# A change to a kernel

A Trainium2 kernel in raw Bass for eight cores. Each change is traced through the code before it is run; then its result is given, and at the end why.

## The inputs

From the reference program:

~~~python
kernel_name = 'mk_cond_resid_d2_seqx_r2_cf0125'
_drawn_inputs = setup_inputs
def setup_inputs(seed: int=0):
    np.random.seed(seed)
    _w = jnp.asarray
    def _rec_inputs():
        import jax
        import jax.numpy as jnp
        _rk = jax.random.key(seed)
        x = -7.109e-05 + 0.9999 * jax.random.normal(jax.random.fold_in(_rk, 1), (128, 128, 1024), jnp.float32)
        _lenS = 128 - jax.random.randint(jax.random.fold_in(_rk, 7), (128,), 0, max(1, 128 // 4) + 1, jnp.int32)
        _lenS2 = 128 - jax.random.randint(jax.random.fold_in(_rk, 8), (128,), 0, max(1, 128 // 4) + 1, jnp.int32)
        itok_B_0_7 = jax.random.randint(jax.random.fold_in(_rk, 11), (128,), 0, 8, jnp.int32)
        itok_B_0_6 = jax.random.randint(jax.random.fold_in(_rk, 12), (128,), 0, 7, jnp.int32)
        return (x, itok_B_0_7, itok_B_0_6)
    x, itok_B_0_7, itok_B_0_6 = _rec_inputs()
    def _L0_cond_setup():
        import jax, jax.numpy as jnp
        import numpy as np
        B, C, D, T, N_SUBJECTS = (128, 128, 128, 1024, 8)
        key = jax.random.key(seed)
        kx, ks, kw = jax.random.split(key, 3)
        x = jax.random.normal(kx, (B, C, T), dtype=jnp.float32)
        subjects = jax.random.randint(ks, (B,), 0, N_SUBJECTS, dtype=jnp.int64)
        weights = jax.random.normal(kw, (N_SUBJECTS, C, D), dtype=jnp.float32) * (1.0 / C ** 0.5)
        return {'x': x, 'subjects': subjects, 'weights': weights}
    _L0_cond_all = _L0_cond_setup()
    _L0_cond_in = {k: v for k, v in _L0_cond_all.items() if k in ('weights',)}
    del _L0_cond_all
    def _L1_cond_setup():
        import jax, jax.numpy as jnp
        import numpy as np
        B, T, D_IN, D_OUT = (16, 1024, 1024, 1024)
        N_ADAPTERS, RANK = (8, 16)
        key = jax.random.key(seed)
        k_x, k_w, k_a, k_b, k_s, k_idx = jax.random.split(key, 6)
        x = jax.random.normal(k_x, (B, T, D_IN), dtype=jnp.float32)
        W = jax.random.normal(k_w, (D_OUT, D_IN), dtype=jnp.float32) * (1.0 / np.sqrt(D_IN))
        A = jax.random.normal(k_a, (N_ADAPTERS, RANK, D_IN), dtype=jnp.float32) * 0.02
        Bm = jax.random.normal(k_b, (N_ADAPTERS, D_OUT, RANK), dtype=jnp.float32) * 0.02
        scalings = jnp.ones((N_ADAPTERS,), dtype=jnp.float32)
        adapter_idx = jax.random.randint(k_idx, (B,), 0, N_ADAPTERS, dtype=jnp.int32)
        return {'x': x, 'W': W, 'A': A, 'Bm': Bm, 'scalings': scalings, 'adapter_idx': adapter_idx}
    _L1_cond_all = _L1_cond_setup()
    _L1_cond_in = {k: v for k, v in _L1_cond_all.items() if k in ('W', 'A', 'Bm', 'scalings')}
    del _L1_cond_all
    return {'x': x, 'itok_B_0_7': itok_B_0_7, 'itok_B_0_6': itok_B_0_6, 'L0_cond_weights': _L0_cond_in['weights'], 'L1_cond_W': _L1_cond_in['W'], 'L1_cond_A': _L1_cond_in['A'], 'L1_cond_Bm': _L1_cond_in['Bm'], 'L1_cond_scalings': _L1_cond_in['scalings']}
def setup_inputs(seed=0):
    import zlib
    import numpy as np
    out = dict(_drawn_inputs(seed))
    spreads = {'L1_cond_scalings': (1.0, 0.2)}
    factors = {}
    for name, (base, spread) in spreads.items():
        noise = np.random.default_rng([zlib.crc32(name.encode()), seed]).standard_normal(out[name].shape)
        drawn = base * np.exp(spread * noise) if base else spread * noise
        out[name] = jnp.asarray(drawn.astype(out[name].dtype))
    for name, factor in factors.items():
        out[name] = (out[name] * factor).astype(out[name].dtype)
    return out
~~~

## The kernel

This version passes the check below. Parts that the changes do not touch are left out, as marked.

~~~python
from contextlib import ExitStack
import concourse.bass as bass
from concourse import mybir
ALU = mybir.AluOpType
ACT = mybir.ActivationFunctionType
F32 = mybir.dt.float32
F32R = mybir.dt.float32r
I32 = mybir.dt.int32
CORES = 8
P = 128
BANK = 512
LEFT_RING = 5
U_RING = 3
Z_RING = 2
WARM_UP = 13
# ... lines 16 to 34 stand in the diff
FIRST_BLOCKS = ["C11", "C21", "C12", "C22"]
U_BLOCKS = ["C11", "C22", "C21", "C12"]
SAMPLE_OF = {"C11": 0, "C12": 0, "C21": 1, "C22": 1}
HALF_OF = {"C11": 1, "C12": 0, "C21": 1, "C22": 0}
def cond_resid_kernel(nc, x, tokens, w0, wt, a_rows, b_rows, out):
    PAIRS, _, _, KH, C = x.shape
    HALF = BANK
# ... lines 42 to 44 left out
    RANK = a_rows.shape[1] // KT
    QUAD = 2 * RANK
    O = 2 * HALF
    PIECE = HALF // 2
    COPIES = P // QUAD
    SPARE = QUAD + PIECE
    AHEAD = LEFT_RING - 1
    HK = KH // 2
# ... lines 53 to 55 left out
    def turn(g):
        return g - D + 1
    def lefts(p, g):
        return g + 1 if p in FIRST_LEFTS else turn(g)
    def plain_done(g, p, name):
        return PLAIN * g + [q[:2] for q in DIRECT[g]].index((p, name)) + 1
# ... lines 62 to 65 left out
    with ExitStack() as ctx:
        def sb(name, shape, dt=F32, scope=ctx):
            return scope.enter_context(nc.sbuf_tensor(name, shape, dt))
        def sem(name):
            return ctx.enter_context(nc.semaphore(name))
        def sems(name, keys):
            return {k: sem(f"{name}_{k}") for k in keys}
        m_quad = sb("m_quad", [P, RANKED, KH, QUAD + HALF], F32R)
        m_hi = sb("m_hi", [P, len(PRODUCTS) - RANKED, KH, HALF], F32R)
        m_lo = sb("m_lo", [P, len(PRODUCTS), KH, HALF], F32R)
# ... lines 76 to 85 left out
        r_hi = sb("r_hi", [P, COPIES, QUAD], F32R)
        r_lo = sb("r_lo", [P, COPIES, QUAD], F32R)
        r_sum = sb("r_sum", [P, 2, QUAD])
# ... lines 89 to 92 left out
        with ExitStack() as prep:
            m_raw = sb("m_raw", [P, len(BLOCKS_M), KH, HALF], F32, prep)
        z_out = sb("z_out", [P, Z_RING, HALF])
        u_rest = sb("u_rest", [P, U_RING - 1, 2, HALF], F32R)
# ... lines 97 to 102 stand in the diff
        g_landed, a_landed = sem("g_landed"), sem("a_landed")
        b_landed = [sem(f"b_landed{s}") for s in range(2)]
        z_stored = [sem(f"z_stored{i}") for i in range(Z_RING)]
        z_first_stored = [sem(f"z_first_stored{i}") for i in range(Z_RING)]
        ident_ready = sem("ident_ready")
        rows_ready = sem("rows_ready")
        m_biased = sems("m_biased", ["B12", "B21"])
# ... lines 110 to 112 left out
        a_started = sem("a_started")
        first_done = sem("first_done")
# ... lines 115 to 120 left out
        c_summed = sems("c_summed", ["C12", "C21", "C22"])
        u_hi_ready = sems("u_hi_ready", U_BLOCKS)
        u_lo_ready = sems("u_lo_ready", U_BLOCKS)
        z_done = sems("z_done", U_BLOCKS)
        z_copied = sems("z_copied", U_BLOCKS)
        g_biased, g_hi_ready, g_lo_ready = sem("g_biased"), sem("g_hi_ready"), sem("g_lo_ready")
        a_differed = sem("a_differed")
        quad_hi_ready = [sem(f"quad_hi_ready{i}") for i in range(2)]
        quad_lo_ready = [sem(f"quad_lo_ready{i}") for i in range(2)]
        first_quad_hi_ready, first_quad_lo_ready = sem("first_quad_hi_ready"), sem("first_quad_lo_ready")
# ... lines 131 to 136 stand in the diff
        stack_hi_ready = [sem(f"stack_hi_ready{s}") for s in range(2)]
        stack_lo_ready = [sem(f"stack_lo_ready{s}") for s in range(2)]
        def acc_data(n):
            return acc[n][:, :, QUAD:QUAD + PIECE]
        def by_piece(ap):
            return ap.rearrange("p (b c) -> p b c", b=2)
# ... lines 143 to 149 stand in the diff
            i = PRODUCTS.index("P4" if p == "B12" else p)
            hi = m_quad[:, i, :, QUAD:QUAD + HALF] if i < RANKED else m_hi[:, i - RANKED, :, :]
            return hi, m_lo[:, i, :, :]
        def quad_columns(first, last, start):
            flat = a_raw[:, :, :].rearrange("p s (k r) -> p (s k) r", r=RANK)
            n = (last - first) * KH
# ... lines 156 to 165 stand in the diff
            return {"S1": s_sum[:, 0, :], "S2": s_sum[:, 1, :], "S3": x_block("A21"), "S4": s_sum[:, 1, :]}.get(
                LEFT[p], x_block(LEFT[p]) if LEFT[p] in BLOCKS_X else None)
        def m_block(name, h):
            return m_raw[:, BLOCKS_M.index(name), h * HK:(h + 1) * HK, :]
# ... lines 170 to 176 stand in the diff
        TABLE_SUM = {"P5": "T1", "P6": "T2", "P7": "T3", "P4": "T4"}
        TABLE_OF = {"B11": "P1", "B21": "P2", "B12": "B12", "B22": "P3"}
        def wait_over(eng, name):
# ... lines 180 to 182 left out
            eng.wait_ge(t_ready["T4" if name == "B22" else "T2"], 2)
        def u_index(name, g):
            return u_seq.index((g, name))
        def u_part(name, g, part):
            m = u_index(name, g)
# ... lines 188 to 193 stand in the diff
        def z_place(m):
            if m < len(FIRST_BLOCKS):
# ... lines 196 to 205 left out
        def wait_left_free(eng, n):
            if n >= LEFT_RING:
# ... lines 208 to 210 left out
                else:
                    eng.wait_ge(first_done, plain_done(g, p, {"P1": "B12", "P7": "B12", "P2": "B22", "P4": "B22"}[p]))
        def wait_table_source(eng, p, h):
            if p in TABLE_SUM:
                eng.wait_ge(t_ready[TABLE_SUM[p]], h + 1)
            elif TABLE_SOURCE[p] in m_biased:
                eng.wait_ge(m_biased[TABLE_SOURCE[p]], pieces(p)[h][1])
            else:
# ... lines 219 to 225 stand in the diff
                wait_over(eng, ("B11", "B12")[i - U_RING - 1])
        block = ctx.enter_context(nc.Block())
        @block.sync
        def _(sp):
            def load_x(name, g):
                if g:
                    p = {"A11": "P1", "A12": "P2", "A21": "P7", "A22": "P4"}[name]
                    sp.wait_ge(left_hi_ready[p], g)
                    sp.wait_ge(left_lo_ready[p], g)
                    if g > D:
                        sp.wait_ge(sum_ready[{"A11": "S3", "A12": "S4", "A21": "S3", "A22": "S1"}[name]], turn(g - 1))
                sp.dma_start(x_block(name), x[g, BLOCKS_X.index(name)].rearrange("p k c -> p (k c)")).then_inc(x_landed[name], 16)
            def load_m(name, h):
                i, j = int(name[1]) - 1, int(name[2]) - 1
                a, b = PIECES[name][h]
                sp.dma_start(m_piece(name, h), wt[i, j, a // HK, :, a % HK * HALF:(a % HK + b - a) * HALF].rearrange("p (k c) -> p k c", k=b - a))\
                  .then_inc(m_landed[name][h], 16)
            def store_z(name, g):
                m = u_index(name, g)
                sp.wait_ge(z_copied[name], g + 1)
                sp.dma_start(out[2 * g + SAMPLE_OF[name], :, HALF_OF[name] * HALF:(HALF_OF[name] + 1) * HALF],
                             z_place(m)).then_inc((z_first_stored if m < len(FIRST_BLOCKS) else z_stored)[m % Z_RING], 16)
            load_x("A11", 0)
# ... lines 249 to 274 stand in the diff
                load_x(name, 3)
            store_z("C22", 1)
            store_z("C11", 2)
# ... lines 278 to 290 left out
        def _(pool):
# ... lines 292 to 294 left out
            def gather_a(g):
                if g:
# ... lines 297 to 307 stand in the diff
                if g:
                    pool.wait_ge(g_hi_ready, g)
# ... lines 310 to 326 left out
            def bias_m(name, h):
                pool.wait_ge(m_landed[name][h], 16)
                for k in range(*PIECES[name][h]):
                    tile = m_raw[:, BLOCKS_M.index(name), k, k * P:(k + 1) * P]
                    nc.gpsimd.tensor_tensor(tile, tile, ident[:, :], ALU.add).then_inc(m_biased[name], 1)
            def make_sum(name, g):
# ... lines 333 to 352 left out
                nc.gpsimd.tensor_tensor(to, ins[0], ins[1], op).then_inc(sum_ready[name], 1)
# ... lines 354 to 357 left out
            pool.wait_ge(rows_ready, 3)
            pool.wait_ge(ident_ready, 2)
# ... lines 360 to 369 stand in the diff
            gather_g(1)
            bias_g(1)
# ... lines 372 to 395 left out
        def _(act):
            def split_left(n):
                if n < len(seq):
                    g, p = seq[n]
                    wait_left_source(act, n)
                    wait_left_free(act, n)
                    nc.scalar.copy(left_hi[:, n % LEFT_RING, :, :].rearrange("p k c -> p (k c)"), left_source(p))\
                      .then_inc(left_hi_ready[p], 1)
            def split_table(p, parts=None):
# ... lines 405 to 411 stand in the diff
                    at = slice(*pieces(p)[i])
                    nc.scalar.copy(table(p)[0][:, at, :], m_raw[:, BLOCKS_M.index(TABLE_SOURCE[p]), at, :]).then_inc(table_hi[p], 1)
            def save_p1(g):
                act.wait_ge(product_done["P1"], turn(g))
                if g > D:
                    act.wait_ge(u_lo_ready["C21"], g)
                else:
                    wait_over(act, "B12")
                nc.scalar.copy(by_piece(chain[:, 0, :]), acc_data("c")).then_inc(p1_saved, 1)
            def split_u(name, g):
                if g < D:
# ... lines 423 to 428 stand in the diff
                    source = acc_data("c")
                else:
                    act.wait_ge(c_summed[name], turn(g))
                    source = by_piece(chain[:, {"C21": 0, "C12": 1, "C22": 2}[name], :])
                wait_u_free(act, name, g)
                nc.scalar.copy(by_piece(u_part(name, g, 0)), source).then_inc(u_hi_ready[name], 1)
            def split_piece(c):
                wait_u_free(act, "C12", PAIRS - 1)
                act.wait_ge(c_summed["C12"], turn(PAIRS - 1) + c)
                nc.scalar.copy(by_piece(u_part("C12", PAIRS - 1, 0))[:, c, :], by_piece(chain[:, 1, :])[:, c, :])\
# ... lines 439 to 456 stand in the diff
                act.wait_ge(g_biased, g + 1)
                if g >= 2:
                    act.wait_ge(z_done["C12" if g - 2 >= D else "C22"], g - 1)
                nc.scalar.copy(g_now[:, g % 2, :, 0, :], g_raw[:, :, :]).then_inc(g_hi_ready, 1)
            def split_b(s, g):
                act.wait_ge(b_landed[s], 16 * (g + 1))
                if g:
                    act.wait_ge(z_done[before_last(s, g - 1)], g)
                nc.scalar.activation(b_now[:, s, :], b_raw[:, s, 0:O], ACT.Copy, scale=b_raw[:, s, O:O + 1]).then_inc(b_hi_ready[s], 1)
            def split_r(s, g):
                if s == 0:
                    if g >= D:
# ... lines 469 to 475 stand in the diff
                if g + s:
                    act.wait_ge(r_mixed[1 - s], g + s)
                nc.scalar.copy(r_hi[:, :, :], source.unsqueeze(1).to_broadcast([P, COPIES, QUAD])).then_inc(r_hi_ready[s], 1)
            def fill_stack(s, g):
                act.wait_ge(r_mixed[s], g + 1)
                if g:
                    act.wait_ge(z_done[before_last(s, g - 1)], g)
                nc.scalar.copy(stack[:, s, :], r_mix_bank(s, g)).then_inc(stack_hi_ready[s], 1)
            def copy_z(name, g):
# ... lines 485 to 490 left out
                elif m >= len(FIRST_BLOCKS):
                    act.wait_ge(z_stored[m % Z_RING], 16 * ((m - len(FIRST_BLOCKS)) // Z_RING))
# ... lines 493 to 495 left out
            act.dma_start(ids[:, :], tokens).then_inc(ids_landed, 16)
            def first_pair():
# ... lines 498 to 559 stand in the diff
                save_p1(g)
                if g > D:
# ... lines 562 to 567 stand in the diff
                copy_z("C22", g - 1)
                if g > D:
                    copy_z("C21", g - 1)
# ... lines 571 to 606 left out
        def _(dve):
            def split_left(n):
                if n < len(seq):
                    g, p = seq[n]
                    wait_left_source(dve, n)
                    wait_left_free(dve, n)
                    dve.wait_ge(left_hi_ready[p], lefts(p, g))
                    nc.vector.tensor_tensor(left_lo[:, n % LEFT_RING, :, :].rearrange("p k c -> p (k c)"), left_source(p),
                                            left_hi[:, n % LEFT_RING, :, :].rearrange("p k c -> p (k c)"), ALU.subtract)\
                      .then_inc(left_lo_ready[p], 1)
# ... lines 617 to 632 left out
            def split_table(p, h):
                wait_table_source(dve, p, h)
                dve.wait_ge(table_hi[p], h + 1)
                at = slice(*pieces(p)[h])
                hi, lo = [t[:, at, :] for t in table(p)]
                nc.vector.tensor_tensor(lo, m_raw[:, BLOCKS_M.index(TABLE_SOURCE[p]), at, :], hi, ALU.subtract).then_inc(table_lo[p], 1)
# ... lines 639 to 655 left out
            def split_u(name, g):
# ... lines 657 to 660 left out
                if g < D or name == "C11":
                    source = acc_data(DIRECT_ACCUMULATOR[g][name] if g < D else "c")
                else:
                    source = by_piece(chain[:, {"C21": 0, "C12": 1, "C22": 2}[name], :])
# ... lines 665 to 675 stand in the diff
                dve.wait_ge(g_hi_ready, g + 1)
                nc.vector.tensor_tensor(g_now[:, g % 2, :, 1, :], g_raw[:, :, :], g_now[:, g % 2, :, 0, :], ALU.subtract)\
                  .then_inc(g_lo_ready, 1)
            def split_b(s, g):
                dve.wait_ge(b_hi_ready[s], g + 1)
                low = b_now[P // 2:P, s, :]
                nc.vector.scalar_tensor_tensor(low, b_raw[P // 2:P, s, 0:O], b_raw[P // 2:P, s, O:O + 1], low, ALU.mult, ALU.subtract)\
# ... lines 683 to 697 stand in the diff
                dve.wait_ge(r_lo_ready[1], g)
# ... lines 699 to 705 stand in the diff
                dve.wait_ge(stack_hi_ready[s], g + 1)
                for q in range(1, COPIES, 2):
                    part = stack[q * QUAD:(q + 1) * QUAD, s, :]
                    nc.vector.tensor_tensor(part, r_mix_bank(s, g)[q * QUAD:(q + 1) * QUAD, :], part, ALU.subtract)\
                      .then_inc(stack_lo_ready[s], 1)
# ... lines 711 to 728 left out
            def first_pair():
                split_left(0)
# ... lines 731 to 793 stand in the diff
                split_table("P4", 0)
                split_quads(1, 2)
                split_table("P4", 1)
# ... lines 797 to 847 left out
        def _(pe):
# ... lines 849 to 860 left out
            def multiply(to, n, i, p, ranked_from, starts, made=False, before=None):
                hi, lo = table(p)
                for k in range(KH):
# ... lines 864 to 868 left out
                    for part, side in ((left_hi, hi), (left_hi, lo), (left_lo, hi)):
                        for b in range(2):
                            if k >= ranked_from and b == 0 and side is hi:
                                at = slice(0 if part is left_hi else RANK, QUAD + PIECE)
# ... lines 873 to 875 left out
                            done = mm(cols, part[:, n % LEFT_RING, k, :], rhs,
                                      start=starts and k == 0 and part is left_hi and side is hi,
                                      stop=k == KH - 1 and part is left_lo, skip_group_check=True)
                return done
# ... lines 880 to 936 stand in the diff
                    pe.wait_ge(r_lo_ready[0], g)
                if p == "P2":
                    pe.wait_ge(p1_saved, turn(g))
                if p == "P6":
                    pe.wait_ge(stack_lo_ready[1], COPIES // 2 * g)
                    pe.wait_ge(r_summed, g)
# ... lines 943 to 955 left out
                if p == "P3":
                    pe.wait_ge(c_summed["C22"], turn(g))
                    pe.wait_ge(r_part_saved, turn(g))
# ... lines 959 to 963 left out
            def mix_r(s, g):
# ... lines 965 to 983 stand in the diff
                    before_g, before = u_seq[i - 2]
                    pe.wait_ge(z_copied[before], before_g + 1)
                for c in range(pieces):
                    cols = slice(c * HALF // pieces, (c + 1) * HALF // pieces)
                    pe.wait_ge(u_hi_ready[name], g + 1 + c)
                    pe.wait_ge(u_lo_ready[name], g + 1 + c)
# ... lines 990 to 992 left out
            def add_rank(name, g):
                s, bank, h = SAMPLE_OF[name], z_bank(u_index(name, g)), HALF_OF[name]
                pe.wait_ge(stack_lo_ready[s], COPIES // 2 * (g + 1))
                pe.wait_ge(b_lo_ready[s], g + 1)
                mm(bank, stack[:, s, :], b_now[:, s, h * HALF:(h + 1) * HALF], start=False, stop=True,
                   skip_group_check=True).then_inc(z_done[name], 1)
            def open_clock():
                pe.wait_ge(ident_ready, 2)
                for _ in range(WARM_UP):
# ... lines 1002 to 1043 stand in the diff
                if g > D:
                    mix_u("C21", g - 1)
# ... lines 1046 to 1069 left out
def kernel(x, itok_B_0_7, itok_B_0_6, L0_cond_weights, L1_cond_W, L1_cond_A, L1_cond_Bm, L1_cond_scalings):
# ... lines 1071 to 1076 left out
    NB, C, T = x.shape
    NA, RANK, _ = A.shape
# ... lines 1079 to 1102 left out
~~~

## The check

Each version is built for the chip and then run in the instruction-level simulator with its race detector on. The run must end, and the outputs must be finite and agree with the reference within bounds. A version can fail by a data race, a semaphore race, a deadlock, NaN or inf, wrong values, a read of memory that it has not written, or a refusal by the build. The simulator fills memory that was never written with NaN and refuses most reads of bytes that still belong to an earlier tile. The race detector takes semaphore waits and drains, with what follows from them, as order. Queue order serves between TensorE's matmuls and transposes, except in the row-tile case below; on another engine it does not order a compute instruction's write after an earlier compute instruction's read, whatever the distance. It also counts as data races, when nothing orders them, two engines on one PSUM bank and 32-partition quadrant, reads included; two matmuls from different row tiles of one tiling mode into one bank and quadrant; and two Pool instructions in which different Q7 cores both read or both write the same 16 partitions, the cores being counted from each operand's start partition. A wait on an engine's compute instruction covers its earlier compute instructions. Most reads of SBUF or PSUM bytes last written under another tensor's name are refused, padding included.

## Change 1, to the kernel above

~~~diff
--- before.py
+++ after.py
@@ -16,19 +16,19 @@
 PITCH = 256
 BLOCKS_X = ["A11", "A12", "A21", "A22"]
 BLOCKS_M = ["B11", "B12", "B22", "B21"]
-PIECES = {"B11": [(0, 1), (1, 2), (2, 3), (3, 4)], "B21": [(0, 1), (1, 2), (2, 3), (3, 4)], "B12": [(0, 2), (2, 4)], "B22": [(0, 2), (2, 4)]}
+PIECES = {"B11": [(0, 1), (1, 2), (2, 3), (3, 4)], "B12": [(0, 1), (1, 2), (2, 3), (3, 4)], "B21": [(0, 2), (2, 4)], "B22": [(0, 2), (2, 4)]}
 PRODUCTS = ["P1", "P2", "P5", "P4", "P6", "P7", "P3"]
 RANKED = 4
 LEFT = {"P1": "A11", "P2": "A12", "P3": "S4", "P4": "A22", "P5": "S1", "P6": "S2", "P7": "S3"}
 ACCUMULATOR = {"P6": "a", "P7": "a", "P4": "a", "P5": "b", "P3": "b", "P1": "c", "P2": "c"}
 ORDER = ["P1", "P2", "P6", "P5", "P7", "P4", "P3"]
-DIRECT = [[("P1", "B11", "b"), ("P7", "B11", "c"), ("P2", "B21", "b"), ("P4", "B21", "c"),
-           ("P1", "B12", "a"), ("P2", "B22", "a"), ("P7", "B12", "b"), ("P4", "B22", "b")],
-          [("P1", "B11", "c"), ("P2", "B21", "c"), ("P7", "B11", "a"), ("P4", "B21", "a"),
+DIRECT = [[("P1", "B11", "b"), ("P7", "B11", "c"), ("P1", "B12", "a"), ("P7", "B12", "z"),
+           ("P2", "B21", "b"), ("P2", "B22", "a"), ("P4", "B21", "c"), ("P4", "B22", "z")],
+          [("P1", "B11", "b"), ("P2", "B21", "b"), ("P7", "B11", "a"), ("P4", "B21", "a"),
            ("P1", "B12", "c"), ("P2", "B22", "c"), ("P7", "B12", "b"), ("P4", "B22", "b")]]
 DIRECT_LEFTS = [["P1", "P7", "P2", "P4"], ["P1", "P2", "P7", "P4"]]
 FIRST_LEFTS = ["P1", "P2", "P7", "P4"]
-DIRECT_ACCUMULATOR = [{"C11": "b", "C21": "c", "C12": "a", "C22": "b"}, {"C11": "c", "C21": "a", "C12": "c", "C22": "b"}]
+DIRECT_ACCUMULATOR = [{"C11": "b", "C21": "c", "C12": "a", "C22": "z"}, {"C11": "b", "C21": "a", "C12": "c", "C22": "b"}]
 DIRECT_LAST = {"C11": ("P2", "B21"), "C21": ("P4", "B21"), "C12": ("P2", "B22"), "C22": ("P4", "B22")}
 D = len(DIRECT)
 PLAIN = len(DIRECT[0])
@@ -97,6 +97,7 @@
         chain = sb("chain", [P, 3, HALF])
         acc = {n: ctx.enter_context(nc.psum_tensor(f"acc_{n}", [P, 2, BANK], F32)) for n in "abc"}
         z_ps = ctx.enter_context(nc.psum_tensor("z_ps", [P, 2, BANK], F32))
+        acc["z"] = z_ps
         ids_landed = sem("ids_landed")
         m_landed = {b: [sem(f"{b}_landed{h}") for h in range(len(PIECES[b]))] for b in BLOCKS_M}
         x_landed = sems("x_landed", BLOCKS_X)
@@ -131,6 +132,7 @@
         b_hi_ready = [sem(f"b_hi_ready{s}") for s in range(2)]
         b_lo_ready = [sem(f"b_lo_ready{s}") for s in range(2)]
         r_part_saved, r_summed = sem("r_part_saved"), sem("r_summed")
+        first_r_part_saved = sem("first_r_part_saved")
         r_hi_ready = [sem(f"r_hi_ready{s}") for s in range(2)]
         r_lo_ready = [sem(f"r_lo_ready{s}") for s in range(2)]
         r_mixed = [sem(f"r_mixed{s}") for s in range(2)]
@@ -143,7 +145,9 @@
         def acc_rank(n):
             return acc[n][:, 0, 0:QUAD]
         def r_mix_bank(s, g):
-            return acc["ca"[s]][:, 0, SPARE:SPARE + P] if g else z_ps[:, s, 0:P]
+            if g < D:
+                return acc[DIRECT_ACCUMULATOR[g][("C11", "C21")[s]]][:, 0, SPARE:SPARE + P]
+            return acc["ca"[s]][:, 0, SPARE:SPARE + P]
         def before_last(s, g):
             return "C12" if s == 0 else "C21" if g >= D else "C22"
         def table(p):
@@ -156,10 +160,14 @@
             return m_quad[:, first:last, :, 0:QUAD].rearrange("p o k r -> p (o k) r"), flat[:, start * KH:start * KH + n, :]
         def quads(group, g):
             if g == 0:
-                return quad_columns(0, 4, 0)
+                return quad_columns(0, 2, 0) if group == 0 else quad_columns(3, 4, 2)
             return quad_columns(0, 3, 0) if group == 0 else quad_columns(3, 4, 3)
         def first_quads(i):
             return quad_columns(i, i + 1, 2 + i)
+        def quads_made(group, g):
+            return g + 1 if group == 0 else 1 if g == 0 else turn(g) + 1
+        def first_quads_made(i, g):
+            return g * (i + 1) + 1
         def x_block(name):
             return x_in[:, BLOCKS_X.index(name), :]
         def left_source(p):
@@ -170,7 +178,7 @@
         def m_piece(name, i):
             return m_raw[:, BLOCKS_M.index(name), slice(*PIECES[name][i]), :]
         def pieces(p):
-            return PIECES[{"P1": "B11", "P2": "B21"}.get(p, "B12")]
+            return PIECES[{"P1": "B11", "B12": "B12"}.get(p, "B22")]
         def parts_up_to(p, k):
             return [a <= k for a, _ in pieces(p)].count(True)
         TABLE_SOURCE = {"P1": "B11", "P2": "B21", "B12": "B12", "P3": "B22", "P5": "B11", "P7": "B12", "P6": "B22", "P4": "B21"}
@@ -188,6 +196,8 @@
             i = m % U_RING
             if 0 < m < U_RING:
                 return m_hi[:, PRODUCTS.index("P6") - RANKED, 2 * (m - 1) + part, :]
+            if m == U_RING:
+                return m_lo[:, PRODUCTS.index("P6"), part, :]
             return u_first[:, part, :] if i == 0 else u_rest[:, i - 1, part, :]
         def z_bank(m):
             return z_ps[:, m % 2, :] if m < len(u_seq) - 1 else acc["c"][:, 1, :]
@@ -219,7 +229,7 @@
                 eng.wait_ge(m_landed[TABLE_SOURCE[p]][h], 16)
         def wait_u_free(eng, name, g):
             i = u_index(name, g)
-            if i >= U_RING:
+            if i > U_RING:
                 before_g, before = u_seq[i - U_RING]
                 eng.wait_ge(z_done[before], before_g + 1)
             if U_RING < i < 2 * U_RING:
@@ -249,26 +259,22 @@
             for h in range(4):
                 load_m("B11", h)
             load_x("A21", 0)
+            load_m("B12", 0)
+            load_m("B12", 1)
+            sp.wait_ge(a_started, 2)
+            load_m("B12", 2)
+            load_m("B12", 3)
             load_x("A12", 0)
             load_m("B21", 0)
             load_m("B21", 1)
-            sp.wait_ge(a_started, 2)
-            load_m("B21", 2)
-            load_m("B21", 3)
+            load_m("B22", 0)
+            load_m("B22", 1)
             load_x("A22", 0)
-            for name in ("B12", "B22"):
-                for h in range(2):
-                    load_m(name, h)
-            for name in ("A11", "A12", "A21", "A22"):
-                load_x(name, 1)
-            store_z("C11", 0)
-            store_z("C21", 0)
-            load_x("A11", 2)
-            load_x("A12", 2)
-            store_z("C12", 0)
-            load_x("A21", 2)
-            store_z("C22", 0)
-            load_x("A22", 2)
+            for g in (1, 2):
+                for name in ("A11", "A12", "A21", "A22"):
+                    load_x(name, g)
+            for name in FIRST_BLOCKS:
+                store_z(name, 0)
             for name in FIRST_BLOCKS[:3]:
                 store_z(name, 1)
             for name in ("A11", "A21", "A12", "A22"):
@@ -297,11 +303,13 @@
                     pool.wait_ge(quad_hi_ready[0], g)
                     pool.wait_ge(quad_lo_ready[0], g)
                     if g > D:
-                        pool.wait_ge(quad_hi_ready[1], turn(g - 1))
-                        pool.wait_ge(quad_lo_ready[1], turn(g - 1))
-                    elif g == D:
-                        pool.wait_ge(first_quad_hi_ready, 2)
-                        pool.wait_ge(first_quad_lo_ready, 2)
+                        pool.wait_ge(quad_hi_ready[1], turn(g - 1) + 1)
+                        pool.wait_ge(quad_lo_ready[1], turn(g - 1) + 1)
+                    else:
+                        pool.wait_ge(quad_hi_ready[1], 1)
+                        pool.wait_ge(quad_lo_ready[1], 1)
+                        pool.wait_ge(first_quad_hi_ready, 1 if g == 1 else 3)
+                        pool.wait_ge(first_quad_lo_ready, 1 if g == 1 else 3)
                 for s in range(2):
                     gather(a_raw[:, s, :], a_rows, 1, 2 * g + s, a_landed, a_started)
             def gather_g(g):
@@ -360,10 +368,10 @@
             gather_a(0)
             gather_g(0)
             for i in range(4):
-                bias_m("B21", i)
+                bias_m("B12", i)
+            bias_m("B21", 0)
+            bias_m("B21", 1)
             bias_g(0)
-            bias_m("B12", 0)
-            bias_m("B12", 1)
             gather_b(0, 0)
             gather_b(1, 0)
             gather_a(1)
@@ -405,7 +413,7 @@
                 if p == "P4":
                     act.wait_ge(first_done, plain_done(D - 1, "P7", "B12"))
                 if p == "P6":
-                    for m in range(1, U_RING):
+                    for m in range(1, U_RING + 1):
                         act.wait_ge(z_done[FIRST_BLOCKS[m]], 1)
                 for i in parts or range(len(pieces(p))):
                     wait_table_source(act, p, i)
@@ -423,6 +431,8 @@
                     act.wait_ge(first_done, block_done(g, name))
                     if name == "C21":
                         act.wait_ge(r_summed, g + 1)
+                    if (g, name) == (0, "C22"):
+                        act.wait_ge(first_r_part_saved, 1)
                     source = acc_data(DIRECT_ACCUMULATOR[g][name])
                 elif name == "C11":
                     act.wait_ge(product_done["P2"], turn(g))
@@ -439,18 +449,18 @@
                   .then_inc(u_hi_ready["C12"], 1)
             def split_quads(group, g):
                 if 1 <= g <= D and group == 0:
-                    act.wait_ge(first_done, PLAIN * (g - 1) + len(FIRST_LEFTS))
+                    act.wait_ge(first_done, max(plain_done(g - 1, *DIRECT_LAST[c]) for c in ("C11", "C21")))
                 elif g > D:
                     for p in (("P1", "P2", "P5"), ("P4",))[group]:
                         act.wait_ge(product_done[p], turn(g - 1))
-                if group == 0:
+                if group == 0 or g == 0:
                     act.wait_ge(a_landed, 32 * (g + 1))
                 else:
                     act.wait_ge(a_differed, turn(g))
                 cols, raw = quads(group, g)
                 nc.scalar.copy(cols[:, :, RANK:QUAD], raw).then_inc(quad_hi_ready[group], 1)
-            def split_first_quads(i):
-                act.wait_ge(first_done, plain_done(1, ("P1", "P2")[i], ("B11", "B21")[i]))
+            def split_first_quads(i, g):
+                act.wait_ge(first_done, plain_done(g, ("P1", "P2")[i], ("B11", "B21")[i]))
                 cols, raw = first_quads(i)
                 nc.scalar.copy(cols[:, :, RANK:QUAD], raw).then_inc(first_quad_hi_ready, 1)
             def split_g(g):
@@ -469,7 +479,7 @@
                         act.wait_ge(product_done["P2"], turn(g))
                     else:
                         act.wait_ge(first_done, block_done(g, "C11"))
-                    source = acc_rank("c" if g else "b")
+                    source = acc_rank(DIRECT_ACCUMULATOR[g]["C11"] if g < D else "c")
                 else:
                     act.wait_ge(r_summed, g + 1)
                     source = r_sum[:, 1, :]
@@ -498,62 +508,63 @@
                 split_left(0)
                 split_table("P1")
                 split_left(1)
+                split_table("B12", (0, 1))
+                split_quads(0, 0)
+                split_quads(1, 0)
+                split_table("B12", (2, 3))
                 split_left(2)
-                split_quads(0, 0)
                 split_table("P2")
+                split_table("P5", (0,))
+                split_table("P3")
                 split_left(3)
-                split_table("B12", (0,))
                 split_g(0)
                 split_u("C11", 0)
                 split_r(0, 0)
-                split_table("B12", (1,))
-                split_table("P3")
+                split_first_quads(1, 0)
+                split_table("P5", (1,))
+                split_u("C12", 0)
+                fill_stack(0, 0)
+                split_left(4)
+                split_b(0, 0)
+                split_quads(0, 1)
                 split_r(1, 0)
-                fill_stack(0, 0)
                 split_u("C21", 0)
-                split_b(0, 0)
+                split_left(5)
+                split_u("C22", 0)
                 fill_stack(1, 0)
-                split_left(4)
-                split_quads(0, 1)
-                split_left(5)
-                split_table("P5")
-                split_u("C12", 0)
                 split_b(1, 0)
                 split_g(1)
-                copy_z("C11", 0)
                 split_left(6)
                 split_table("P7", (0,))
-                copy_z("C21", 0)
-                split_u("C22", 0)
+                split_first_quads(0, 1)
+                split_left(7)
                 split_table("P7", (1,))
-                split_left(7)
             def second_pair():
-                split_first_quads(0)
-                copy_z("C12", 0)
-                split_table("P6", (0,))
-                split_first_quads(1)
+                split_first_quads(1, 1)
                 split_u("C11", 1)
                 split_r(0, 1)
+                copy_z("C11", 0)
+                copy_z("C21", 0)
+                fill_stack(0, 1)
+                copy_z("C12", 0)
+                split_r(1, 1)
+                split_u("C21", 1)
+                split_b(0, 1)
+                split_quads(0, 2)
+                split_left(8)
                 copy_z("C22", 0)
-                split_table("P6", (1,))
-                split_b(0, 1)
-                split_left(8)
-                fill_stack(0, 1)
-                split_u("C21", 1)
-                split_r(1, 1)
-                split_quads(0, 2)
+                split_g(2)
+                split_left(9)
+                fill_stack(1, 1)
                 split_b(1, 1)
-                split_left(9)
+                split_table("P6")
+                split_u("C12", 1)
                 copy_z("C11", 1)
-                fill_stack(1, 1)
-                split_g(2)
-                split_u("C12", 1)
                 split_left(10)
                 copy_z("C21", 1)
                 split_left(11)
                 split_table("P4")
                 split_quads(1, 2)
-                copy_z("C12", 1)
                 split_u("C22", 1)
             def pair_start(g):
                 n = base(g) + AHEAD
@@ -562,6 +573,8 @@
                     fill_stack(1, g - 1)
                     split_u("C12", g - 1)
                 split_left(n)
+                if g == D:
+                    copy_z("C12", g - 1)
                 split_left(n + 1)
                 split_u("C11", g)
                 split_r(0, g)
@@ -665,11 +678,11 @@
                 nc.vector.tensor_tensor(by_piece(u_part(name, g, 1)), source, by_piece(u_part(name, g, 0)), ALU.subtract)\
                   .then_inc(u_lo_ready[name], 1)
             def split_quads(group, g):
-                dve.wait_ge(quad_hi_ready[group], turn(g) if group else g + 1)
+                dve.wait_ge(quad_hi_ready[group], quads_made(group, g))
                 cols, raw = quads(group, g)
                 nc.vector.tensor_tensor(cols[:, :, 0:RANK], raw, cols[:, :, RANK:QUAD], ALU.subtract).then_inc(quad_lo_ready[group], 1)
-            def split_first_quads(i):
-                dve.wait_ge(first_quad_hi_ready, i + 1)
+            def split_first_quads(i, g):
+                dve.wait_ge(first_quad_hi_ready, first_quads_made(i, g))
                 cols, raw = first_quads(i)
                 nc.vector.tensor_tensor(cols[:, :, 0:RANK], raw, cols[:, :, RANK:QUAD], ALU.subtract).then_inc(first_quad_lo_ready, 1)
             def split_g(g):
@@ -683,15 +696,20 @@
                   .then_inc(b_lo_ready[s], 1)
             def save_r_part(g):
                 dve.wait_ge(product_done["P5"], turn(g))
-                if g > D:
-                    dve.wait_ge(r_summed, g)
+                dve.wait_ge(r_summed, g if g > D else 1)
                 nc.vector.tensor_copy(r_sum[:, 0, :], acc_rank("b")).then_inc(r_part_saved, 1)
+            def save_first_r_part():
+                dve.wait_ge(first_done, plain_done(0, "P7", "B12"))
+                nc.vector.tensor_copy(r_sum[:, 0, :], acc_rank("z")).then_inc(first_r_part_saved, 1)
             def sum_r(g):
                 if g < D:
                     dve.wait_ge(first_done, block_done(g, "C21"))
                     if g:
                         dve.wait_ge(r_lo_ready[1], g)
-                    nc.vector.tensor_copy(r_sum[:, 1, :], acc_rank(DIRECT_ACCUMULATOR[g]["C21"])).then_inc(r_summed, 1)
+                        nc.vector.tensor_copy(r_sum[:, 1, :], acc_rank(DIRECT_ACCUMULATOR[g]["C21"])).then_inc(r_summed, 1)
+                    else:
+                        dve.wait_ge(first_r_part_saved, 1)
+                        nc.vector.tensor_tensor(r_sum[:, 1, :], acc_rank("c"), r_sum[:, 0, :], ALU.add).then_inc(r_summed, 1)
                     return
                 dve.wait_ge(product_done["P4"], turn(g))
                 dve.wait_ge(r_part_saved, turn(g))
@@ -699,7 +717,7 @@
                 nc.vector.tensor_tensor(r_sum[:, 1, :], acc_rank("a"), r_sum[:, 0, :], ALU.add).then_inc(r_summed, 1)
             def split_r(s, g):
                 dve.wait_ge(r_hi_ready[s], g + 1)
-                source = acc_rank("c" if g else "b") if s == 0 else r_sum[:, 1, :]
+                source = acc_rank(DIRECT_ACCUMULATOR[g]["C11"] if g < D else "c") if s == 0 else r_sum[:, 1, :]
                 nc.vector.tensor_tensor(r_lo[:, :, :], source.unsqueeze(1).to_broadcast([P, COPIES, QUAD]), r_hi[:, :, :],
                                         ALU.subtract).then_inc(r_lo_ready[s], 1)
             def fill_stack(s, g):
@@ -731,63 +749,68 @@
                 for i in range(4):
                     split_table("P1", i)
                 split_left(1)
+                split_table("B12", 0)
+                split_table("B12", 1)
+                split_quads(0, 0)
+                split_quads(1, 0)
+                split_table("B12", 2)
+                split_table("B12", 3)
                 split_left(2)
-                split_quads(0, 0)
-                for i in range(4):
-                    split_table("P2", i)
+                make_t("T1", 0)
+                split_table("P2", 0)
+                split_table("P2", 1)
+                split_table("P5", 0)
+                split_table("P3", 0)
+                split_table("P3", 1)
                 split_left(3)
-                split_table("B12", 0)
+                save_first_r_part()
                 split_g(0)
                 split_u("C11", 0)
                 split_r(0, 0)
-                split_table("B12", 1)
-                make_t("T1", 0)
-                split_table("P3", 0)
+                split_first_quads(1, 0)
+                make_t("T1", 1)
+                split_table("P5", 1)
+                split_u("C12", 0)
+                fill_stack(0, 0)
+                split_left(4)
+                split_b(0, 0)
                 sum_r(0)
-                split_table("P3", 1)
+                split_quads(0, 1)
                 split_r(1, 0)
-                fill_stack(0, 0)
                 split_u("C21", 0)
-                make_t("T1", 1)
+                split_left(5)
+                make_t("T3", 0)
+                split_u("C22", 0)
                 fill_stack(1, 0)
-                split_b(0, 0)
-                split_left(4)
-                split_quads(0, 1)
-                split_u("C12", 0)
-                make_t("T3", 0)
+                make_t("T2", 0)
                 split_b(1, 0)
-                split_left(5)
-                split_table("P5", 0)
-                split_table("P5", 1)
+                split_g(1)
                 split_left(6)
-                make_t("T2", 0)
-                split_u("C22", 0)
                 make_t("T3", 1)
                 make_t("T2", 1)
-                split_g(1)
+                split_first_quads(0, 1)
+                split_left(7)
                 split_table("P7", 0)
-                split_left(7)
             def second_pair():
-                split_first_quads(0)
-                split_table("P7", 1)
-                split_first_quads(1)
-                split_table("P6", 0)
+                split_first_quads(1, 1)
                 split_u("C11", 1)
                 split_r(0, 1)
-                split_b(0, 1)
-                split_table("P6", 1)
+                split_table("P7", 1)
                 fill_stack(0, 1)
-                split_left(8)
                 make_t("T4", 0)
                 sum_r(1)
+                split_r(1, 1)
                 split_u("C21", 1)
-                split_r(1, 1)
+                split_b(0, 1)
                 split_quads(0, 2)
-                split_b(1, 1)
-                make_t("T4", 1)
+                split_left(8)
+                split_g(2)
                 split_left(9)
                 fill_stack(1, 1)
-                split_g(2)
+                split_b(1, 1)
+                split_table("P6", 0)
+                make_t("T4", 1)
+                split_table("P6", 1)
                 split_u("C12", 1)
                 split_left(10)
                 split_left(11)
@@ -880,57 +903,55 @@
             def rank_only(to, left, slot):
                 for k in range(KH):
                     for part, at in ((left_hi, slice(0, QUAD)), (left_lo, slice(RANK, QUAD))):
-                        done = mm(to[:, 0, at], part[:, left, k, :], m_quad[:, slot, k, at], start=False,
-                                  stop=k == KH - 1, skip_group_check=True)
-                return done
+                        mm(to[:, 0, at], part[:, left, k, :], m_quad[:, slot, k, at], start=False,
+                           stop=k == KH - 1, skip_group_check=True)
             def plain_product(g, q):
                 p, name, n = DIRECT[g][q]
                 left, right = (len(FIRST_LEFTS) * g + DIRECT_LEFTS[g].index(p)) % LEFT_RING, TABLE_OF[name]
-                slot = {"P1": 0, "P7": 0, "P2": 1, "P4": 1}[p]
                 pe.wait_ge(left_hi_ready[p], g + 1)
                 pe.wait_ge(left_lo_ready[p], g + 1)
-                if g == 0 and q in (0, 1, 3):
-                    ranked_from = KH
-                elif q < len(FIRST_LEFTS):
+                slot = {"B11": 0, "B21": 1, "B12": 3, "B22": None}[name]
+                ranked_from = KH
+                if (g, p, name) == (0, "P7", "B12"):
+                    ranked_from = 0
+                    pe.wait_ge(quad_hi_ready[1], quads_made(1, 0))
+                    pe.wait_ge(quad_lo_ready[1], quads_made(1, 0))
+                elif name in ("B11", "B21") and (g or name == "B21"):
                     ranked_from = 0
                     if p in ("P7", "P4"):
-                        pe.wait_ge(first_quad_hi_ready, slot + 1)
-                        pe.wait_ge(first_quad_lo_ready, slot + 1)
+                        pe.wait_ge(first_quad_hi_ready, first_quads_made(slot, g))
+                        pe.wait_ge(first_quad_lo_ready, first_quads_made(slot, g))
                     else:
-                        pe.wait_ge(quad_hi_ready[0], g + 1)
-                        pe.wait_ge(quad_lo_ready[0], g + 1)
-                else:
-                    ranked_from = KH
+                        pe.wait_ge(quad_hi_ready[0], quads_made(0, g))
+                        pe.wait_ge(quad_lo_ready[0], quads_made(0, g))
                 starts = name in ("B11", "B12")
-                if starts and g == 0 and q == 6:
-                    pe.wait_ge(u_lo_ready["C11"], 1)
-                    pe.wait_ge(r_lo_ready[0], 1)
+                if (g, q) == (0, 7):
+                    pe.wait_ge(first_r_part_saved, 1)
                 if starts and g == 1:
                     if q == 0:
-                        pe.wait_ge(u_lo_ready["C21"], 1)
-                        pe.wait_ge(r_summed, 1)
+                        pe.wait_ge(u_lo_ready["C11"], 1)
+                        pe.wait_ge(stack_lo_ready[0], COPIES // 2)
                     if q == 2:
                         pe.wait_ge(u_lo_ready["C12"], 1)
                     if q == 4:
+                        pe.wait_ge(u_lo_ready["C21"], 1)
+                        pe.wait_ge(stack_lo_ready[1], COPIES // 2)
+                    if q == 6:
                         pe.wait_ge(u_lo_ready["C11"], 2)
                         pe.wait_ge(stack_lo_ready[0], COPIES // 2 * 2)
-                    if q == 6:
-                        pe.wait_ge(u_lo_ready["C22"], 1)
                 def rank_of_first():
+                    pe.wait_ge(quad_hi_ready[0], 1)
+                    pe.wait_ge(quad_lo_ready[0], 1)
                     rank_only(acc["b"], DIRECT_LEFTS[0].index("P1"), 0)
-                    rank_only(acc["c"], DIRECT_LEFTS[0].index("P7"), 2)
-                done = multiply(acc[n], left, slot, right, ranked_from, starts, made=g == 0,
-                                before=(HK, rank_of_first) if (g, q) == (0, 2) else None)
-                if (g, q) == (0, 3):
-                    done = rank_only(acc["c"], left, 3)
-                done.then_inc(first_done, 1)
+                multiply(acc[n], left, slot, right, ranked_from, starts, made=g == 0,
+                         before=(HK, rank_of_first) if (g, q) == (0, 3) else None).then_inc(first_done, 1)
             def product(p, g):
                 i, n = PRODUCTS.index(p), seq.index((g, p))
                 pe.wait_ge(left_hi_ready[p], lefts(p, g))
                 pe.wait_ge(left_lo_ready[p], lefts(p, g))
                 if i < RANKED:
-                    pe.wait_ge(quad_hi_ready[i // 3], turn(g) if i // 3 else g + 1)
-                    pe.wait_ge(quad_lo_ready[i // 3], turn(g) if i // 3 else g + 1)
+                    pe.wait_ge(quad_hi_ready[i // 3], quads_made(i // 3, g))
+                    pe.wait_ge(quad_lo_ready[i // 3], quads_made(i // 3, g))
                 if p == "P1":
                     pe.wait_ge(stack_lo_ready[0], COPIES // 2 * g)
                     pe.wait_ge(u_lo_ready["C11" if g > D else "C12"], g)
@@ -965,19 +986,19 @@
                 pe.wait_ge(r_hi_ready[s], g + 1)
                 pe.wait_ge(r_lo_ready[s], g + 1)
                 pe.wait_ge(g_lo_ready, g + 1)
+                pe.wait_ge(*((u_lo_ready["C11"], g + 1) if s == 0 else (c_summed["C21"], turn(g)) if g >= D
+                             else (u_lo_ready["C21"], g + 1)))
                 if g:
-                    pe.wait_ge(*((u_lo_ready["C11"], g + 1) if s == 0 else (c_summed["C21"], turn(g)) if g >= D
-                                 else (u_lo_ready["C21"], g + 1)))
                     pe.wait_ge(stack_lo_ready[s], COPIES // 2 * g)
                 for part, half in ((r_hi, 0), (r_hi, 1), (r_lo, 0)):
                     done = mm(r_mix_bank(s, g), part[:, :, :].rearrange("p q r -> p (q r)"), g_now[:, g % 2, s, half, :],
-                              start=(g, half) == (0, 0) and part is r_hi, stop=part is r_lo, skip_group_check=True)
+                              start=False, stop=part is r_lo, skip_group_check=True)
                 done.then_inc(r_mixed[s], 1)
             def mix_u(name, g, pieces=1):
                 s, i = SAMPLE_OF[name], u_index(name, g)
                 pe.wait_ge(g_lo_ready, g + 1)
                 if i < 2:
-                    pe.wait_ge(stack_lo_ready[i], COPIES // 2)
+                    pe.wait_ge(u_lo_ready["C22"], 1)
                 elif i == len(u_seq) - 1:
                     pe.wait_ge(u_lo_ready["C11"], PAIRS)
                 else:
@@ -1002,42 +1023,41 @@
                     mm(z_ps[:, 0, 0:P], ident[:, :], ident[:, :], start=True, stop=True)
             def plain_pairs():
                 open_clock()
-                for q in range(4):
+                for q in range(6):
                     plain_product(0, q)
                 mix_r(0, 0)
-                plain_product(0, 4)
+                plain_product(0, 6)
+                plain_product(0, 7)
                 mix_r(1, 0)
+                plain_product(1, 0)
                 mix_u("C11", 0)
-                plain_product(0, 5)
+                plain_product(1, 1)
+                add_rank("C11", 0)
                 mix_u("C21", 0)
-                plain_product(0, 6)
-                add_rank("C11", 0)
-                plain_product(0, 7)
+                plain_product(1, 2)
                 add_rank("C21", 0)
+                mix_r(0, 1)
                 mix_u("C12", 0)
-                plain_product(1, 0)
+                plain_product(1, 3)
                 add_rank("C12", 0)
                 mix_u("C22", 0)
-                plain_product(1, 1)
+                plain_product(1, 4)
                 add_rank("C22", 0)
-                plain_product(1, 2)
-                mix_r(0, 1)
-                plain_product(1, 3)
+                mix_r(1, 1)
                 mix_u("C11", 1)
-                plain_product(1, 4)
-                mix_r(1, 1)
+                plain_product(1, 5)
                 add_rank("C11", 1)
-                plain_product(1, 5)
                 mix_u("C21", 1)
                 plain_product(1, 6)
                 add_rank("C21", 1)
-                mix_u("C12", 1)
                 plain_product(1, 7)
-                add_rank("C12", 1)
             def pair(g):
                 product("P1", g)
                 if g > D:
                     mix_r(1, g - 1)
+                else:
+                    mix_u("C12", g - 1)
+                    add_rank("C12", g - 1)
                 mix_u("C22", g - 1)
                 product("P2", g)
                 add_rank("C22", g - 1)
~~~

### Trace

1. Hunks in order.
- Constants: `PIECES` gives B12 four pieces and B21 two. `DIRECT` reorders pair 0 and adds accumulator "z". Pair 1's C11 goes to b.
- `acc["z"] = z_ps`; new semaphore `first_r_part_saved`.
- `r_mix_bank` moves to spare columns of b/c (pair 0) and b/a (pair 1).
- `quads(…, 0)` splits into slots 0-1 and slot 3, with the counters `quads_made` and `first_quads_made`.
- `pieces` remaps. `u_part(3)` moves to `m_lo` P6, and `wait_u_free` starts at i > 3.
- SP and Pool orders change, with new `gather_a` waits.
- ACT and DVE get new guards, `save_first_r_part`, and reordered lists.
- PE: `rank_only`, `plain_product`, `mix_r` with start=False, `mix_u`, and the order of both plain pairs.

2. Pieces. B12 now loads one k per DMA as B11 did, and B21 two as B12 did, so `load_m` index forms stay in range. `bias_m` increments once per k, so `pieces(p)[h][1]` gives 1,2,3,4 for B12 and 2,4 for P2. `pieces("P2")` returns B22's list, which equals B21's. P5, P7, P6 and P4 stay in halves, matching `t_ready` h+1. `make_t` and part of `wait_over` are left out, so any fixed count there cannot be judged.

3. Rank slots, pair 0. `a_raw` runs sample by K half: index 0 for A11, 1 A12, 2 A21, 3 A22. `quads(0,0)` puts 0,1 in slots 0,1. `quads(1,0)` puts 2 in slot 3, the slot of table "B12", which `(P7,B12,z)` reads with `slot` 3. `first_quads(1)` puts 3 in slot 1 after `plain_done(0,"P2","B21")` = 5, for `(P4,B21,c)`. P1's rank comes from `rank_of_first` in q=3, with slot 0 and left 0. So b gets A11+A12, z gets A21, c gets A22, each once.

4. Counters. `first_quad_*` increments run (1,0), (0,1), (1,1), that is 1, 2, 3; `g*(i+1)+1` gives 1, 2, 3. Group 1 gives 1 at g=0, 2 at g=2, 3 at g=3. `gather_a(1)` asks 1 of each, `gather_a(2)` asks `first_quad` 3, `gather_a(3)` asks group 1 for 2. All agree.

5. Does left slot 0 get overwritten before `rank_of_first` reads it? `split_left(5)` needs only P1/B12, count 3, while the rank read sits in q=3. But ACT has passed `split_quads(0, 1)`, which waits for max(5,7)=7, and DVE waits for `left_hi_ready`. ACT's earlier wait closes it. The same 7 protects slots 0-2 of `m_quad`.

6. Accumulation bits. The PSUM page of the Trainium skill says that a write without the first flag overwrites where the bit is clear, and that the flag clears the whole bank in the written quadrants.
- b's bank 0 is cleared by q=0. Columns 0:32 are first written by `rank_only`, and 288:416 by `mix_r(0,0)`; both overwrite and then add.
- c is cleared by q=1 and written at 288:416 only by `mix_r(1,0)`.
- Pair 1: b cleared by (1,0), a by (1,2), before `mix_r(0,1)` and `mix_r(1,1)`.
- z is cleared by q=3 after the warm-up, rank columns included; q=3 also writes them, since `ranked_from` is 0.

No stale sum results.

7. PSUM sharing, z. DVE reads z rank columns after count 4, while PE goes to b, a, b, c. q=7 waits for `first_r_part_saved`, and so does ACT's `split_u("C22",0)`. DVE's `split_u` follows `u_hi_ready`. `mix_u` with i<2 waits for `u_lo_ready["C22"]`, so both z banks are drained before C11 and C21 start there.

8. PSUM sharing, a/b/c. `sum_r(0)` reads c after 7. ACT's C21 copy waits for `r_summed`; `mix_r(1,0)` waits for `u_lo_ready["C21"]`. (1,0) reuses b after `u_lo_ready["C11"]` 1 and `stack_lo_ready[0]` 2. (1,2) reuses a after C12. (1,4) reuses c after C21 and stack 1. (1,6) reuses b after C11's second and stack count 4. P1 of pair 2 takes c after C12's second. P6 takes a after `r_summed` 2 and stack 4, behind `mix_r(1,1)`, which saw u_lo C21 at 2. Whether DVE's C11 read is ordered with ACT's `split_r(0,g)` lies in the left-out lines of DVE's `split_u`; the order on both engines is as before.

9. `r_sum`. DVE writes part 0, then `sum_r(0)` waits for its own `first_r_part_saved`. `save_r_part(2)` waits `r_summed` 1 before overwriting it. The add has one PSUM and one SBUF input, which is legal on VectorE.

10. U places. m=3 goes to `m_lo` P6, rows 0 and 1. `split_table("P6")` now waits `z_done` for C21, C12 and C22, and DVE follows `table_hi`, so the lo write is behind C22's matmuls. m=6 returns to `u_first` after `z_done["C22"]`, later on PE than C11. m=4 and 5 keep their waits. Could `z_place` of the first four overlap `m_lo` P6? Its body is left out, yet the old P6 split waited for no store, so such an overlap would already have been unordered.

11. Deadlock walk, first pair. ACT: P1, B12, quads, P2, P5(0), P3; DVE makes T1 half 0 before P2 and so serves P5(0). PE runs q0-q5. `mix_r(0,0)` needs u_lo and r_lo of C11, issued after count 5. q6 needs `first_quads(1,0)`, count 5. q7, `mix_r(1,0)`, then (1,0) with quads 2, released at 7. (1,2) needs `first_quads(0,1)`, released at 9. No cycle.

12. Second pair. ACT's `first_quads(1,1)` needs 10; `split_u("C11",1)` needs `z_done["C21"]`, given after (1,2). Copies C11, C21 precede `fill_stack(0,1)`, which needs `z_done["C12"]`; PE reaches that after `mix_u("C12",0)` and (1,3). `mix_u("C21",1)` needs `z_copied["C22"]`, behind `split_b(0,1)` and `split_quads(0,2)`. Those need Pool's `gather_b(0,1)` and `gather_a(2)`, whose place among the sums is left out; `gather_a(2)` itself asks only counts already reached. `copy_z("C12",1)` moves after `split_left(12)`, and PE issues that block inside pair 2 after P1, which needs only `u_lo_ready["C12"]` 2. SP's store of it precedes pair 3's loads, which left 12 does not need.

13. Stores now follow all pair 2 loads; those need lefts 4-7, none of which waits for a store in printed lines.

14. Weighing: no fault in printed lines. What remains is left-out code: `make_t` counts and the Pool order, either of which could hang. The riskiest new access is the pair 0 use of `z_ps` as an accumulator, closed by `pe.wait_ge(u_lo_ready["C22"], 1)` and the `first_r_part_saved` waits. The forecast is a pass.

Verdict before the run: it passes the check (chance of passing: 75 in 100).

### Result

The version passed the check. It also gave the right result on a Trainium2 chip.

## Why change 1 passed

A near version deadlocked:

~~~text
DeadlockException: Deadlock detected!
simulate(): machine quiescent with 9 timeline(s) still parked — deadlock:
  Core 0: PE waits for DVE, DVE waits for PE.
  Core 0: PE is stuck at I-2345 (EventSemaphore, just before kernel.py:1012): u_lo_ready_C22 (Sem187) is 0 and must be >= 1. DVE I-1374 (TensorTensor, kernel.py:678) would add 1, but comes 1 instruction after I-1373, where DVE is stuck; 7 more instructions would add to it.
  Core 0: DVE is stuck at I-1373 (EventSemaphore, just before kernel.py:678): z_done_C11 (Sem190) is 0 and must be >= 1. PE I-2379 (Matmult, kernel.py:1018) would add 1, but comes 31 instructions after I-2345, where PE is stuck; 7 more instructions would add to it.
[cut]
~~~

From that version to this one:

~~~diff
--- before.py
+++ after.py
@@ -230,5 +230,5 @@
         def wait_u_free(eng, name, g):
             i = u_index(name, g)
-            if i >= U_RING:
+            if i > U_RING:
                 before_g, before = u_seq[i - U_RING]
                 eng.wait_ge(z_done[before], before_g + 1)
~~~

The change could most easily have broken at the fourth u block, `split_u("C22", 0)`. PE now holds the matmuls of `mix_u("C11", 0)` behind `pe.wait_ge(u_lo_ready["C22"], 1)`, because C22 of pair 0 is accumulated in `z_ps` and must be drained before z results go there. So C22's split must not wait for any z result.

`u_seq` index 3 is (0, "C22"), and `U_RING` is 3. With `if i >= U_RING:`, index 3 waits for `z_done["C11"]` to reach 1, the wait for the block three places earlier. The near version's message names this cycle: PE is stuck on `u_lo_ready_C22` at 0, DVE on `z_done_C11` at 0, and PE I-2379, which would raise it, comes 31 instructions after PE's stuck I-2345.

`if i > U_RING:` removes the wait for index 3 alone. That is safe because `if m == U_RING:` gives block 3 its own place in `m_lo` for P6 instead of `u_first`, and the P6 split waits for C21, C12 and C22 through `range(1, U_RING + 1)`. The deciding rule comes from the code and the message: no wait may depend on work that its own signal releases.

The trace in hindsight. The forecast was right, but no step closed the sharpest risk. Step 7 quotes the PE wait on C22 and step 10 the new place, yet step 11 says "No cycle" without following `split_u("C22", 0)` through `wait_u_free`; the conclusion holds.

Step 12 is false in "which needs only `u_lo_ready["C12"]` 2": P1 of pair 2 also waits for left count 3, quad count 3, `stack_lo_ready[0]` 4 and `r_lo_ready[0]` 2.

The other counts recompute: 5, 7, 9 and 10 on `first_done`; 1, 2, 3 on `first_quad_*`. Steps 2, 8, 10, 12 and 14 name left-out lines; the pass settles those doubts for the check, and the chip run gave the right result.

To carry over. When a PSUM buffer gains a second use and a new wait guards its handover, follow the awaited split through every slot wait it makes, at the first index where the ring wraps, and see that none needs a result issued after the new wait.
